# A change to a kernel

A Trainium2 kernel in Tile. Each change is traced through the code before it is run; then its result is given, and at the end why.

## The inputs

From the reference program:

~~~python
kernel_name = 'mk_seq_preln_d1_jaxref_r4_9ed6d1'
_drawn_inputs = setup_inputs
def setup_inputs(seed: int=0):
    np.random.seed(seed)
    _w = jnp.asarray
    def _L0_attn_setup():
        import jax, jax.numpy as jnp
        import numpy as np
        DIM = 256
        HEADS = 16
        DIM_HEAD = 64
        DIM_INNER = HEADS * DIM_HEAD
        def rms_norm(x, gamma):
            eps = 1e-12
            norm = jnp.maximum(jnp.linalg.norm(x, axis=-1, keepdims=True), eps)
            return x / norm * x.shape[-1] ** 0.5 * (gamma + 1.0)
        key = jax.random.key(seed)
        k1, k2, k3 = jax.random.split(key, 3)
        x = jax.random.normal(k1, (2, 512, DIM), dtype=jnp.float32)
        gamma = jnp.zeros((DIM,), dtype=jnp.float32)
        w_qkv = jax.random.normal(k2, (DIM, DIM_INNER * 3), dtype=jnp.float32) * DIM ** (-0.5)
        w_out = jax.random.normal(k3, (DIM_INNER, DIM), dtype=jnp.float32) * DIM_INNER ** (-0.5)
        return {'x': x, 'gamma': gamma, 'w_qkv': w_qkv, 'w_out': w_out}
    _L0_attn_in = _L0_attn_setup()
    def _L0_ffn_setup():
        import jax, jax.numpy as jnp
        import numpy as np
        NUM_EXPERTS = 8
        TOP_K = 2
        key = jax.random.key(seed)
        ks = jax.random.split(key, 4)
        B, S, H, F = (4, 1024, 256, 1024)
        x = jax.random.normal(ks[0], (B, S, H), dtype=jnp.float32)
        router_w = jax.random.normal(ks[1], (H, NUM_EXPERTS), dtype=jnp.float32) * 0.02
        w1 = jax.random.normal(ks[2], (H, F), dtype=jnp.float32) * 0.02
        b1 = jnp.zeros((F,), dtype=jnp.float32)
        w2 = jax.random.normal(ks[3], (F, H), dtype=jnp.float32) * 0.02
        b2 = jnp.zeros((H,), dtype=jnp.float32)
        return {'x': x, 'router_w': router_w, 'w1': w1, 'b1': b1, 'w2': w2, 'b2': b2}
    _L0_ffn_in = _L0_ffn_setup()
    _d = {'L0_attn_x': _L0_attn_in['x'], 'L0_attn_gamma': _L0_attn_in['gamma'], 'L0_attn_w_qkv': _L0_attn_in['w_qkv'], 'L0_attn_w_out': _L0_attn_in['w_out'], 'L0_ffn_router_w': _L0_ffn_in['router_w'], 'L0_ffn_w1': _L0_ffn_in['w1'], 'L0_ffn_b1': _L0_ffn_in['b1'], 'L0_ffn_w2': _L0_ffn_in['w2'], 'L0_ffn_b2': _L0_ffn_in['b2']}
    _x0 = _d['L0_attn_x']
    _d['L0_attn_x'] = jax.random.normal(jax.random.fold_in(jax.random.key(seed), 1), (8, 512, 256), dtype=_x0.dtype)
    del _x0
    return _d
def setup_inputs(seed=0):
    import zlib
    import numpy as np
    out = dict(_drawn_inputs(seed))
    spreads = {'L0_attn_gamma': (0.0, 0.416), 'L0_ffn_b1': (0.0, 0.1), 'L0_ffn_b2': (0.0, 0.1)}
    factors = {'L0_ffn_router_w': 8.0}
    for name, (base, spread) in spreads.items():
        noise = np.random.default_rng([zlib.crc32(name.encode()), seed]).standard_normal(out[name].shape)
        drawn = base * np.exp(spread * noise) if base else spread * noise
        out[name] = jnp.asarray(drawn.astype(out[name].dtype))
    for name, factor in factors.items():
        out[name] = (out[name] * factor).astype(out[name].dtype)
    return out
~~~

## The kernel

This version passes the check below. Parts that the changes do not touch are left out, as marked.

~~~python
from contextlib import ExitStack
from math import log
import concourse.bass as bass
import concourse.tile as tile
from concourse import mybir
from concourse.bass import ts
from concourse.masks import make_identity
from concourse._compat import with_exitstack
F32 = mybir.dt.float32
F32R = mybir.dt.float32r
F16 = mybir.dt.float16
U32 = mybir.dt.uint32
AF = mybir.ActivationFunctionType
ALU = mybir.AluOpType
AX = mybir.AxisListType
PSUM = bass.MemoryType.PSUM
DRAM = bass.MemoryType.DRAM
HEADS = 16
DH = 64
LN_EPS = 1e-5
NORM_EPS = 1e-12
P = 128
KEEP = False
# ... lines 24 to 40 stand in the diff
    def __init__(self, tc, engine, on=False):
        self.tc, self.engine, self.on, self.last = tc, engine, on, None
        self.behind = False
    def __getattr__(self, name):
        method = getattr(self.engine, name)
        def issue(*args, **kw):
            i = method(*args, **kw)
            if self.on or self.behind:
                if self.last is not None:
                    self.tc.add_manual_dep(
                        i.ins, self.last.name,
# ... lines 52 to 82 left out
):
    nc = Core(tc)
    nc.keep_order(True)
    B, S, D = x.shape
    INNER = HEADS * DH
    NE = router_w.shape[1]
    NF = w1.shape[1] // P
    NT = S // P
    NC = D // P
    NP = HEADS // 2
    NTA = B * NT
    const = ctx.enter_context(tc.tile_pool(name="const", bufs=1))
    stat = ctx.enter_context(tc.tile_pool(name="stat", bufs=1))
    tiny = ctx.enter_context(tc.tile_pool(name="tiny", bufs=3))
    stage = ctx.enter_context(tc.tile_pool(name="stage", bufs=6))
    dram = ctx.enter_context(tc.tile_pool(name="dram", bufs=1, space=DRAM))
# ... lines 99 to 101 left out
    def load_x(b, queues=(nc.sync,)):
        xs[b] = const.tile([P, NT, D], F32, tag="x", name=f"x{b}", bufs=2)
        for i, q in enumerate(queues):
            rows = ts(i, NT // len(queues))
            q.dma_start(out=xs[b][:, rows, :], in_=xr[b][:, rows, :])
    def staged(name, src, eng, shape=(NC, 512)):
        t = stage.tile([P, *shape], F32, tag="stage", name=name)
        eng.dma_start(out=t, in_=src)
        return t
    wqkv_r = w_qkv.rearrange("(c p) f -> p c f", p=P)
    load_x(0, (nc.sync, nc.scalar))
    gam = const.tile([P, NC], F32, name="gam")
    nc.sync.dma_start(out=gam, in_=gamma.rearrange("(c p) -> p c", p=P))
    raw = {}
    for name, off, eng in (
        ("q0", 0, nc.scalar), ("k0", INNER, nc.sync), ("v0", 2 * INNER, nc.sync),
        ("v1", 2 * INNER + 512, nc.sync), ("q1", 512, nc.sync), ("k1", INNER + 512, nc.sync),
    ):
        raw[name] = staged(f"w_{name}", wqkv_r[:, :, off : off + 512], eng)
    load_x(1)
    w_r = const.tile([P, NC, NE], F32, name="w_r")
    b_1 = const.tile([P, NF], F32, name="b_1")
    b_2 = const.tile([P, D], F32, name="b_2")
    def load_small():
        nc.sync.dma_start(out=w_r, in_=router_w.rearrange("(c p) e -> p c e", p=P))
        nc.sync.dma_start(out=b_1, in_=b1.rearrange("(c p) -> p c", p=P))
        nc.sync.dma_start(out=b_2, in_=b2.partition_broadcast(P))
    ident = const.tile([P, P], F32, name="ident")
    make_identity(tc.nc, ident)
    halves = const.tile([P, 2, NT], F32, name="halves")
    nc.vector.memset(halves[:, 0, :], -0.5)
    nc.vector.memset(halves[:, 1, :], 0.5)
    ones = const.tile([P, P], F32R, name="ones")
# ... lines 135 to 142 stand in the diff
    def split(hi, lo, src, eng):
        nc.scalar.copy(hi, src)
        return lambda: eng.tensor_tensor(lo, src, hi.bitcast(F32), ALU.subtract)
    def part_qk(n, half, c):
        hs, cs = slice(half * 8, half * 8 + 8), ts("qk".index(n), DH)
        src = raw[f"{n}{half}"].rearrange("p c (h e) -> p c h e", e=DH)[:, c]
        return wqk[0][:, c, hs, cs], wqk[1][:, c, hs, cs], src
    x2d = [dram.tile([P, NT, D], F32, tag=f"x2_{b}", name=f"x2_{b}") for b in range(B)]
    yTd = [dram.tile([P, NC, 2, S], F32, tag=f"yT_{b}", name=f"yT_{b}") for b in range(B)]
# ... lines 152 to 172 stand in the diff
        def square_wv(c, j):
            if j not in wsq:
                wsq[j] = stage.tile([P, NC, 512], F32R, tag="stage", name=f"wsq{j}")
            nc.scalar.activation(
                wsq[j][:, c, :], raw[f"v{j}"][:, c, :], AF.Square, scale=gam1[:, c : c + 1]
            )
        def sum_wv(j):
            pn = bank(f"pn{j}")
            for i in range(4):
                for c in range(NC):
                    nc.tensor.matmul(
                        pn[:, 2 * i : 2 * i + 2], wsq[j][:, c, ts(i, P)], ones[:, 0:2],
# ... lines 185 to 187 left out
        def find_scales(j, pn):
# ... lines 189 to 193 left out
            v.tensor_scalar(u, u, 3, None, ALU.add)
            v.tensor_scalar(u, u, 1, None, ALU.logical_shift_right)
            s = stat.tile([P, 4], U32, name=f"s_{j}")
            v.tensor_scalar(s, u, -1, 202, ALU.mult, ALU.add)
            si = stat.tile([P, 4], U32, name=f"si_{j}")
            v.tensor_scalar(si, u, 52, None, ALU.add)
# ... lines 200 to 203 left out
        def place_scales(j):
            diag[j] = stage.tile([P, 4, P], F32R, tag="stage", name=f"dg{j}")
            for i in range(4):
                nc.scalar.activation(
                    diag[j][:, i, :], ident, AF.Copy, scale=scales[j][0][:, i : i + 1]
                )
        def spread_scales(j):
            ps = bank(f"ps{j}")
            for i in range(4):
                nc.tensor.matmul(ps[:, ts(i, P)], ones, diag[j][:, i, :], start=True, stop=True)
            return None, lambda: [scale_wv(c, j, ps) for c in range(NC)]
        def scale_wv(c, j, ps):
            rv = raw[f"v{j}"][:, c, :]
            nc.vector.tensor_tensor(rv, rv, ps, ALU.mult)
        def split_wv(c, j, eng):
            cols = ts(j, 512)
            return split(wv[0][:, c, cols], wv[1][:, c, cols], raw[f"v{j}"][:, c, :], eng)
        raw_o = {}
        def load_wo(j):
            wo_r = w_out.rearrange("(c p) d -> p c d", p=P)
            raw_o[j] = staged(f"w_o{j}", wo_r[:, ts(j, 4), :], nc.sync, (4, D))
        def split_wo(k):
            t = raw_o[k // 4][:, k % 4, :]
            nc.vector.tensor_scalar(t, t, scales[k // 4][1][:, k % 4 : k % 4 + 1], None, ALU.mult)
            return split(wo[0][:, k, :], wo[1][:, k, :], t, nc.vector)
        def split_wr():
            hi, lo = wr[:, :, 0:NE], wr[:, :, NE : 2 * NE]
            return split(hi, lo, w_r, nc.vector)
        norm1, norm2 = {}, {}
        def new_norm(norm, b, tag):
            norm[b] = [tiny.tile([P, NT], F32, tag=f"{n}{tag}", name=n) for n in ("nm", "ssq")]
        def square(nm, ssq, xt, t):
            sq = e_p.tile([P, D], F32, tag="e", name="sq")
            c = slice(t, t + 1)
            nc.scalar.activation(sq, xt[:, t, :], AF.Square, bias=nm[:, c], accum_out=ssq[:, c])
        def sums1(b, ts_):
# ... lines 240 to 242 left out
            nc.vector.tensor_reduce(nm, xs[b][:, ts_, :], AX.X, ALU.add)
            nc.vector.tensor_scalar_mul(nm, nm, -1.0 / D)
        def scale1(b):
            ssq = norm1[b][1]
            t = tiny.tile([P, 2, NT], F32, tag="pow1", name="pow1")
            nc.vector.tensor_scalar(t[:, 0, :], ssq, 1.0 / D, LN_EPS, ALU.mult, ALU.add)
# ... lines 249 to 258 left out
        def scale1_product(b):
            norm, rstd = norm1[b][2:]
            nc.vector.scalar_tensor_tensor(norm, rstd, float(D) ** 0.5, norm, ALU.mult, ALU.mult)
        SCALE1 = (scale1, scale1_length, scale1_floor, scale1_invert, scale1_product)
        xn = {}
        def normalize(norm, b, t, tag):
            if t == 0:
                xn[tag, b] = work.tile([P, NT, D], F32, tag="xn", name=f"{tag}{b}")
            nm, _, sc = norm[b][:3]
            c = slice(t, t + 1)
            nc.vector.tensor_scalar(
                xn[tag, b][:, t, :], xs[b][:, t, :], nm[:, c], sc[:, c], ALU.add, ALU.mult
            )
        def transpose_x(b, c):
            if c == 0:
                xnT[b] = work.tile([P, NC, 2, S], F32R, tag="xnT", name=f"xnT{b}")
            pt = bank("pt")
            for t in range(NT):
                nc.tensor.transpose(pt[:, ts(t, P)], xn["x", b][:, t, ts(c, P)], ident)
            g = gam1[:, c : c + 1]
            hi, lo = xnT[b][:, c, 0, :], xnT[b][:, c, 1, :]
            return (
                lambda: nc.scalar.activation(hi, pt, AF.Copy, scale=g),
                lambda: nc.vector.scalar_tensor_tensor(
                    lo, pt, g, hi.bitcast(F32), ALU.mult, ALU.subtract
                ),
            )
        PARTS = ((0, 0), (1, 0), (0, 1))
        def make_v(b, t, j):
            pm = bank("pv")
            k = 0
            for c in range(NC):
                for i, m in PARTS:
                    nc.tensor.matmul(
                        pm, xnT[b][:, c, i, ts(t, P)], wv[m][:, c, ts(j, 512)],
# ... lines 294 to 300 stand in the diff
                lambda: nc.vector.tensor_tensor(
                    vt[:, :, DH + 2 : VW], src, vt[:, :, 0:DH], ALU.subtract
                ),
            )
        def qkv(g):
            b, h = divmod(g, HEADS)
            pm = bank("pqk")
            k = 0
            for c in range(NC):
                for i, m in PARTS:
                    nc.tensor.matmul(
                        pm, wqk[m][:, c, h, :], xnT[b][:, c, i, :],
                        start=(k == 0), stop=(k == 3 * NC - 1),
# ... lines 314 to 388 stand in the diff
                O[g // 2] = o_p.tile([P, NT, P], F32, tag="O", name=f"O{g // 2}")
            nc.vector.tensor_tensor(
                O[g // 2][:, :, ts(h % 2, DH)], po.pop(g)[:, :, 0:DH],
                rden.to_broadcast([P, NT, DH]), ALU.mult,
            )
        def transpose_o(p):
            pt = bank("pot")
            for t in range(NT):
                nc.tensor.transpose(pt[:, ts(t, P)], O[p][:, t, :], ident)
            O.pop(p)
            OT[p] = stage.tile([P, 2, S], F32R, tag="stage", name=f"OT{p}")
            hi, lo = OT[p][:, 0, :], OT[p][:, 1, :]
            return (
                lambda: nc.scalar.copy(hi, pt),
                lambda: nc.vector.tensor_tensor(lo, pt, hi.bitcast(F32), ALU.subtract),
            )
        def project(b, half, t):
            pm = bank("pp")
            k = 0
            for p in range(half * NP // 2, (half + 1) * NP // 2):
                o = OT[b * NP + p]
                for i, m in PARTS:
                    nc.tensor.matmul(
                        pm[:, :D], o[:, i, ts(t, P)], wo[m][:, p, :],
                        start=(k == 0), stop=(k == 3 * NP // 2 - 1),
                    )
                    k += 1
            xt = xs[b][:, t, :]
            if half == 0:
                return None, lambda: nc.vector.tensor_tensor(xt, pm[:, :D], xt, ALU.add)
            if t == 0:
                new_norm(norm2, b, 2)
            nm = norm2[b][0][:, t : t + 1]
            def add():
                nc.vector.scalar_tensor_tensor(
                    xt, pm[:, :D], 1.0, xt, ALU.mult, ALU.add, accum_out=nm
                )
                nc.sync.dma_start(out=x2d[b][:, t, :], in_=xt)
                nc.vector.tensor_scalar_mul(nm, nm, -1.0 / D)
            return None, add
        def square1(b, t):
            square(*norm1[b][:2], xs[b], t)
        def square2(b, t):
            square(*norm2[b][:2], xs[b], t)
        def scale2(b):
            t = tiny.tile([P, NT], F32, tag="pow2", name="pow2")
            nc.vector.tensor_scalar(t, norm2[b][1], 1.0 / D, LN_EPS, ALU.mult, ALU.add)
            nc.gpsimd.tensor_tensor(t, t, halves[:, 0, :], ALU.pow)
            norm2[b].append(t)
        yTs, lgT = {}, {}
        def transpose_y(b, c):
            py = bank("py")
            for t in range(NT):
                nc.tensor.transpose(py[:, ts(t, P)], xn["y", b][:, t, ts(c, P)], ident)
            yT = stage.tile([P, 2, S], F32R, tag="stage", name=f"yT{b}_{c}")
            yTs[b, c] = yT
            hi, lo = yT[:, 0, :], yT[:, 1, :]
            def high():
                nc.scalar.copy(hi, py)
                nc.sync.dma_start(out=yTd[b][:, c, 0], in_=hi.bitcast(F32))
            def low():
                nc.vector.tensor_tensor(lo, py, hi.bitcast(F32), ALU.subtract)
                nc.sync.dma_start(out=yTd[b][:, c, 1], in_=lo.bitcast(F32))
            return high, low
        def router_logits(b):
            pl = bank("pl")
            for c in range(NC):
                yT = yTs.pop((b, c))
                nc.tensor.matmul(
                    pl[0 : 2 * NE, :], wr[:, c, :], yT[:, 0, :],
                    start=(c == 0), stop=False, skip_group_check=True,
                )
                nc.tensor.matmul(
                    pl[0:NE, :], wr[:, c, 0:NE], yT[:, 1, :],
                    start=False, stop=(c == NC - 1), skip_group_check=True,
                )
            lgT[b] = e_p.tile([2 * NE, S], F32, tag="e", name="lgT")
            return lambda: nc.scalar.copy(lgT[b], pl[0 : 2 * NE, :]), None
        def transpose_logits(b):
            pr = bank("pr")
            for t in range(NT):
                nc.tensor.transpose(
                    pr[:, ts(t, 2 * NE)], lgT[b][:, ts(t, P)], ident[0 : 2 * NE, 0 : 2 * NE]
                )
            lg = tiny.tile([P, NT, 2 * NE], F32, tag="lg", name="lg")
# ... lines 474 to 476 left out
        def route(b):
            prob = tiny.tile([P, NT, NE], F32, tag="prob", name="prob")
            one = tiny.tile([P, NT, 1], F32, tag="one", name="one")
            best = tiny.tile([P, NT, 8], F32, tag="best", name="best")
# ... lines 481 to 484 left out
            return [
                lambda: v.tensor_tensor(
                    prob, lgs[b][:, :, 0:NE], lgs[b][:, :, NE : 2 * NE], ALU.add
                ),
                lambda: v.tensor_reduce(one, prob, AX.X, ALU.max),
                lambda: v.tensor_tensor(prob, prob, ones8, ALU.subtract),
                lambda: nc.scalar.activation(prob, prob, AF.Exp),
                lambda: v.tensor_reduce(one, prob, AX.X, ALU.add),
                lambda: v.reciprocal(one, one),
                lambda: v.tensor_tensor(prob, prob, ones8, ALU.mult),
                lambda: [best_of(t) for t in range(NT)],
                lambda: v.tensor_reduce(one, tops, AX.X, ALU.add),
                lambda: v.reciprocal(one, one),
                lambda: v.tensor_tensor(tops, tops, one.to_broadcast([P, NT, 2]), ALU.mult),
                lambda: v.tensor_reduce(comb[:, b, :], tops, AX.X, ALU.add),
            ]
        def both(fn, *args):
# ... lines 502 to 515 stand in the diff
            square(*norm1[0], xs[0], t)
        nc.vector.tensor_scalar_add(gam1, gam, 1.0)
        scale1(0)
        lows = [split(*part_qk("q", 0, c), nc.vector) for c in range(NC)]
        lows += [split(*part_qk("k", 0, c), nc.gpsimd) for c in range(NC)]
        for low in lows:
            low()
        for fn in SCALE1[1:]:
            fn(0)
        for t in range(NT):
            normalize(norm1, 0, t, "x")
        for c in range(NC):
            square_wv(c, 0)
        parts = [transpose_x(0, c) for c in range(NC)]
        for high, _ in parts:
            high()
# ... lines 532 to 579 stand in the diff
        def at(slot, pos, fn, *args):
            units.setdefault((slot, pos), []).append((fn, args))
        bits = ([], [])
        def bit(row, slot, fn, *args):
            bits[row].append((slot, fn, args))
        held = []
        def take(s, n=1):
            last = held[:]
            held.clear()
            for row in bits:
                for _ in range(n):
                    if row and row[0][0] <= s:
                        _, fn, args = row.pop(0)
                        nc.vector.behind, nc.scalar.behind = BV, BA
                        rest = fn(*args)
                        nc.vector.behind = nc.scalar.behind = False
                        if rest:
                            held.append(rest)
            for rest in last:
                rest()
        routes = {}
        def route_step(b, k):
            if k == 0:
                routes[b] = route(b)
            routes[b][k]()
        NH = B * HEADS
# ... lines 606 to 618 stand in the diff
                for t, slot in enumerate(SECOND):
                    at(s0 + 16 + slot // 1, "ab"[slot % 1 > 0], project, b, 1, t)
                    bit(1, s0 + 16 + slot + 0.5, square2, b, t)
                n = s0 + 16.5 + SECOND[-1]
                bit(1, n, scale2, b)
                for t in range(NT):
                    bit(1, n, normalize, norm2, b, t, "y")
                if b + 2 < B:
                    at(s0 + LB, "d", load_x, b + 2)
                for c in range(NC):
                    at(s0 + 16 + YT + c, "ba"[c], transpose_y, b, c)
                at(s0 + 16 + YT + 1, "b", router_logits, b)
                at(s0 + 16 + YT + 3, "a", transpose_logits, b)
                for k in range(12):
                    bit(1, s0 + 16 + RT, route_step, b, k)
                for t in range(NT if b else 0):
                    bit(0, s0 + SUMS[t], sums1, b + 1, slice(t, t + 1))
                    bit(0, s0 + SUMS[t], square1, b + 1, t)
                for fn in SCALE1:
                    bit(0, s0 + (SC if b else L1), fn, b + 1)
# ... lines 639 to 645 stand in the diff
                parts = fn(*args)
                if parts:
                    later.append(parts)
            return later
        def finish(later):
            for parts in later:
# ... lines 652 to 658 stand in the diff
                ffn_w[n] = const.tile(shape, F32R, tag=f"big{n - 1}", name=f"w{n}s")
            if n == 1:
                if j == 0:
                    ffn_raw[n] = work.tile([P, 2, NC, 512], F32, tag="xnT", name="w_1")
                t = ffn_raw[n][:, j]
                src = w1.rearrange("(c p) f -> p c f", p=P)[:, :, ts(j, 512)]
            else:
                pool, tag = ((const, "x"), (work, "xn"))[j]
                bufs = {"bufs": 2} if j == 0 else {}
                t = pool.tile([P, NT, D], F32, tag=tag, name=f"w_2{j}", **bufs)
                src = w2.rearrange("(c p) d -> p c d", p=P)[:, ts(j, 4), :]
            nc.sync.dma_start(out=t, in_=src)
            ffn_raw[n, j] = t
        def split_w(n, j, i, eng):
            w, t = ffn_w[n], ffn_raw[n, j]
            if n == 1:
                return split(w[:, 0, i, ts(j, 512)], w[:, 1, i, ts(j, 512)], t[:, i, :], eng)
            else:
                r, q = slice(4 * j + 2 * i, 4 * j + 2 * i + 2), slice(2 * i, 2 * i + 2)
                return split(w[:, 0, r, :], w[:, 1, r, :], t[:, q, :], eng)
        def both_w(*args):
            split_w(*args)()
        def load_y(b):
            yT[b] = []
            if b % 2:
                both_c = work.tile([P, NC, 2, S], F32R, tag="xnT", name=f"y_{b}")
            for c in range(NC):
                if b % 2:
                    t = both_c[:, c]
                else:
                    t = stage.tile([P, 2, S], F32R, tag="stage", name=f"y_{b}_{c}")
# ... lines 690 to 710 stand in the diff
                    nc.tensor.matmul(
                        ph, ffn_w[1][:, m, c, ts(f, P)], yT[b][c][:, i, :],
                        start=(k == 0), stop=(k == 3 * NC - 1),
                    )
                    k += 1
            h = e_p.tile([P, S], F32, tag="e", name="h")
            hi, lo = hs[b, f]
            def gelu():
                for dst in (h, hi):
                    nc.scalar.activation(dst, ph, AF.Gelu_apprx_tanh, bias=b_1[:, f : f + 1])
# ... lines 721 to 727 stand in the diff
                for i, m in PARTS:
                    nc.tensor.matmul(
                        pf[:, :D], hs[b, f][i][:, ts(t, P)], ffn_w[2][:, m, f, :],
                        start=(k == 0), stop=(k == 3 * NF - 1),
                    )
                    k += 1
            r = res[b][:, t, :]
            nc.vector.tensor_tensor(r, pf[:, :D], b_2, ALU.add)
            nc.vector.scalar_tensor_tensor(
                r, r, comb[:, b, t : t + 1], x2[b][:, t, :], ALU.mult, ALU.add
            )
            nc.sync.dma_start(out=outr[b][:, t, :], in_=r)
        for j in range(2):
            at(NH - 4, "d", load_w, 1, j)
            at(NH - 4, "d", load_w, 2, j)
        for n in (1, 2):
            for j in range(2):
                for i in range(2):
                    if n == 1:
                        bit(1, NH - 2 + j * 0.5, split_w, n, j, i, nc.vector)
        at(NH - 1, "d", load_y, 0)
        for c in range(NC):
            bit(0, 0, split, *part_qk("q", 1, c), nc.vector)
            bit(0, 0, split, *part_qk("k", 1, c), nc.gpsimd)
        bit(0, 4, split_wr)
        at(S1, "b", sum_wv, 1)
        bit(1, S1 + 1.1, place_scales, 1)
        at(S1 + 1, "b", spread_scales, 1)
        for c in range(NC):
            bit(1, S1 + 2.1, split_wv, c, 1, (nc.vector, nc.gpsimd)[c])
        for j in range(2):
            at(LW + LV * j, "d", load_wo, j)
        at(3, "d", load_small)
        for k in range(NP):
# ... lines 762 to 830 stand in the diff
        take(NH + 9)
        b = B - 1
        tail = []
        for t in range(NT):
            tail += [(both_w, 2, t // 2, t % 2, nc.vector), (both, project, b, 1, t)]
        tail += [(square2, b, t) for t in range(NT)] + [(scale2, b), None, None]
        tail += [(normalize, norm2, b, t, "y") for t in range(NT)] + [None, None]
        for c in range(NC):
            tail += [(both, transpose_y, b, c), None]
        tail += [(both, router_logits, b), None, None, (both, transpose_logits, b), None]
# ... lines 841 to 843 left out
        both(transpose_o, NH // 2 - 1)
        finish([first_rows])
        def step(fn, *args):
            fn(*args)
            if tail:
                item = tail.pop(0)
# ... lines 850 to 868 left out
def kernel(**inputs):
# ... lines 870 to 884 left out
    for i, (shape, dtype) in enumerate(_OUTS):
        dt = _mybir.dt.from_np(_np.dtype(dtype))
        args.append(nc.dram_tensor(f"out_{i}_dram", shape, dt, kind="ExternalOutput").ap())
# ... lines 888 to 890 left out
    got = tuple(r.results[0][f"out_{i}_dram"] for i in range(len(_OUTS)))
    return got[0]
~~~

## The check

Each version is built for the chip and then run in the instruction-level simulator with its race detector on. The run must end, and the outputs must be finite and agree with the reference within bounds. A version can fail by a data race, a semaphore race, a deadlock, NaN or inf, wrong values, a read of memory that it has not written, or a refusal by the build. The simulator fills memory that was never written with NaN and refuses most reads of bytes that still belong to an earlier tile. Tile gives a tile its slot at its first write; tiles of one tag take their slots in the order in which the code first writes them, while other ready work may be reordered; a deadlock over slots is found when the kernel is built.

## Change 1, to the kernel above

~~~diff
--- before.py
+++ after.py
@@ -24,17 +24,30 @@
 PIN = 127
 FREE = 3
 V1 = 4
+SPLIT = 1
+CP = 3
+CQ = lambda nc: nc.sync
+PVD = 2
+EB, SB, TB = 4, 2, 2
+PW = (2, 2, 2, 2)
+X = PVD - 2
+PIPE = 0
+HL = 1
+TT = (1, 1)
 WARM = 40
-KEEPS = (False, False, False, False)
+KEEPS = (True,) * 4
 BV, BA = False, False
-FIRST, LAST_FIRST, SECOND = (9.5, 10.5, 11.5, 12), (12.5, 13.5, 14, 14.5), (2, 3.5, 4, 5.5)
-V_LOW, V_HIGH = (-2.5, -1.5, -1, 0), (1.5, 6, 7, 8)
-YT = 7
-SUMS, SC, NX, RT = (8, 8.5, 9, 9.5), 10, 11, 11.5
+FIRST, LAST_FIRST, SECOND = (10.5, 11.5, 12.5, 13), (13.5, 14.5, 15, 15.5), (3, 4.5, 5, 6.5)
+V_LOW, V_HIGH = (-1.5, -0.5, 0, 1), (2.5, 7, 8, 9)
+V_FIRST = (0, 0.5, 1.5, 2)
+YT = 8 + X
+SUMS, SC, NX, RT = (9, 9.5, 10, 10.5), 11, 12, 12.5 + X
+FIRST, LAST_FIRST, SECOND = ([v + X for v in r] for r in (FIRST, LAST_FIRST, SECOND))
+TX = 13
 L1 = 5
 S1 = 0
-LX, LW, LV, LB, F2 = 6, 4, 1, 22, 5
-RING = 4
+LX, LW, LV, LB, F2 = 6, 4, 1, 23 + X, 5
+RING = 3
 SHIFT = 10
 VW = 130
 class Ordered:
@@ -135,8 +148,6 @@
     nc.vector.memset(ones.bitcast(F32), 1.0)
     gam1 = const.tile([P, NC], F32, name="gam1")
     first = const.tile([P, 1], F32, name="first")
-    cold = const.tile([P, 256], F16, name="cold")
-    nc.gpsimd.memset(cold, 0.0)
     nc.scalar.activation(first, ones[:, 0:1].bitcast(F32), AF.Exp)
     wqk = [const.tile([P, NC, HEADS, P], F32R, tag=f"big{i}", name=f"wqk{i}") for i in range(2)]
     wr = const.tile([P, NC, 2 * NE], F32R, name="wr")
@@ -152,21 +163,19 @@
     comb = stat.tile([P, B, NT], F32, name="comb")
     with ExitStack() as att:
         work = att.enter_context(tc.tile_pool(name="work", bufs=1))
-        e_p = att.enter_context(tc.tile_pool(name="e", bufs=4))
+        e_p = att.enter_context(tc.tile_pool(name="e", bufs=EB))
         hl_p = att.enter_context(tc.tile_pool(name="hl", bufs=2))
         o_p = att.enter_context(tc.tile_pool(name="o", bufs=2))
-        ps_a = att.enter_context(tc.tile_pool(name="ps_a", bufs=2, space=PSUM))
-        ps_s = att.enter_context(tc.tile_pool(name="ps_s", bufs=2, space=PSUM))
+        ps_s = att.enter_context(tc.tile_pool(name="ps_s", bufs=4, space=PSUM))
         ps_o = att.enter_context(tc.tile_pool(name="ps_o", bufs=1, space=PSUM))
         ps_m = att.enter_context(tc.tile_pool(name="ps_m", bufs=3, space=PSUM))
         def ring(name):
             return [work.tile([P, S], F32R, tag=f"{name}{r}", name=f"{name}{r}") for r in range(RING)]
-        KK, QQ, K1, QL = ring("KK"), ring("QQ"), ring("K1"), ring("QL")
-        VT = [work.tile([P, HEADS, VW], F16, tag=f"VT{r}", name=f"VT{r}") for r in range(2 * NT)]
+        QH, QL, KK = ring("QH"), ring("QL"), ring("KK")
+        VT = [work.tile([P, HEADS, VW], F16, tag=f"VT{r}", name=f"VT{r}") for r in range(NT)]
         wv = [work.tile([P, NC, INNER], F32R, tag=f"wv{i}", name=f"wv{i}") for i in range(2)]
         wo = [work.tile([P, NP, D], F32R, tag=f"wo{i}", name=f"wo{i}") for i in range(2)]
-        MX = [work.tile([P, 32], F32, tag=f"MX{r}", name=f"MX{r}") for r in range(3)]
-        xnT, O, OT, po, hl = {}, {}, {}, {}, {}
+        xnT, O, OT, po, hl, hT = {}, {}, {}, {}, {}, {}
         def bank(name):
             return ps_m.tile([P, S], F32, tag="pm", name=name)
         scales, wsq = {}, {}
@@ -294,7 +303,7 @@
                         start=(k == 0), stop=(k == 3 * NC - 1),
                     )
                     k += 1
-            vt = VT[(b % 2) * NT + t][:, 8 * j : 8 * j + 8, :]
+            vt = VT[t][:, 8 * j : 8 * j + 8, :]
             src = pm.rearrange("p (h e) -> p h e", e=DH)
             return (
                 lambda: nc.scalar.copy(vt[:, :, 0:DH], src),
@@ -314,75 +323,67 @@
                     )
                     k += 1
             r = g % RING
-            kk, qq, k1, ql = KK[r], QQ[r], K1[r], QL[r]
+            qh, ql, kk = QH[r], QL[r], KK[r]
             def copy(dst, src):
-                nc.sync.dma_start(out=dst.bitcast(F32), in_=src.bitcast(F32))
+                CQ(nc).dma_start(out=dst.bitcast(F32), in_=src.bitcast(F32))
             def high():
-                nc.scalar.copy(kk, pm)
-                copy(qq[0:DH, :], kk[0:DH, :])
-                copy(qq[DH:P, :], kk[0:DH, :])
-                copy(k1[0:DH, :], kk[DH:P, :])
+                nc.scalar.copy(qh, pm)
             def low():
-                nc.vector.tensor_tensor(ql, pm, kk.bitcast(F32), ALU.subtract)
-                copy(kk[0:DH, :], ql[DH:P, :])
-            return high, low
-        def find_max(g, t):
-            r = g % RING
-            pa = ps_a.tile([P, S], F32, tag="pa", name="pa")
-            if g < 2:
-                q, k = QQ[r][0:DH], K1[r][0:DH, :]
-            else:
-                q, k = QQ[r], KK[r]
-            nc.tensor.matmul(pa, q[:, ts(t, P)], k, start=True, stop=True)
-            mx = MX[g % len(MX)]
-            return lambda: nc.vector.tensor_reduce(
-                mx[:, t : t + 1], pa, AX.X, ALU.max, negate=True
-            )
-        def place_max(g):
-            mt = tiny.tile([32, P], F32, tag="mt", name=f"mt{g}")
-            for i in range(4):
-                nc.vector.transpose(mt[:, ts(i, 32)], MX[g % len(MX)][ts(i, 32), :])
-            nc.vector.tensor_scalar_add(mt[0:NT, :], mt[0:NT, :], SHIFT * log(2.0) * DH**0.5)
-            dst = QL[g % RING][DH : DH + 1, :].bitcast(F32)
-            nc.sync.dma_start(out=dst.rearrange("o (t q) -> o t q", t=NT), in_=mt[0:NT, :])
-        def scores(g, c):
+                for dst, half in ((ql[0:DH], slice(0, DH)), (kk[DH:P], slice(DH, P))):
+                    nc.vector.tensor_tensor(dst, pm[half], qh[half].bitcast(F32), ALU.subtract)
+            def place():
+                copy(kk[0:DH, :], qh[DH:P, :])
+                copy(qh[DH:P, :], qh[0:DH, :])
+            return high, low, place
+        def scores(g, t):
             r = g % RING
             ps = ps_s.tile([P, S], F32, tag="ps", name="ps")
-            nc.tensor.matmul(ps, KK[r][:, ts(c, P)], QQ[r], start=True, stop=False)
-            nc.tensor.matmul(
-                ps, K1[r][0 : DH + 1, ts(c, P)], QL[r][0 : DH + 1, :], start=False, stop=True
+            for i, q in enumerate((QH[r], QL[r])):
+                nc.tensor.matmul(ps, q[:, ts(t, P)], KK[r], start=(i == 0), stop=(i == 1))
+            if t == 0:
+                hl[g] = [
+                    hl_p.tile([P, NT, S], F16, tag=f"e{i}", name=f"e{i}_{g}", bufs=SB) for i in range(2)
+                ]
+            hi, lo = hl[g][0][:, t, :], hl[g][1][:, t, :]
+            e = e_p.tile([P, S], F32, tag="e", name="e")
+            mx = tiny.tile([P, 1], F32, tag="mx", name="mx", bufs=6)
+            def top():
+                nc.vector.tensor_reduce(mx, ps, AX.X, ALU.max, negate=True)
+                nc.vector.tensor_scalar(mx, mx, DH**-0.5, SHIFT * log(2.0), ALU.mult, ALU.add)
+            def exp():
+                nc.scalar.activation(e, ps, AF.Exp, bias=mx, scale=DH**-0.5)
+            def high():
+                nc.scalar.copy(hi, e)
+            return top, exp, high, lambda eng: eng.tensor_tensor(lo, e, hi, ALU.subtract)
+        def turn(g, i, n, k):
+            if g not in hT:
+                hT[g] = [
+                    hl_p.tile([P, NT, NT, P], F16, tag=f"t{i}", name=f"t{i}_{g}", bufs=TB) for i in range(2)
+                ]
+            rows = ts(k, NT // n)
+            nc.sync.dma_start(
+                out=hT[g][i][:, rows].rearrange("p t c q -> p (t c) q"),
+                in_=hl[g][i][:, rows].rearrange("p t s -> p (t s)"),
+                transpose=True,
             )
-            if c == 0:
-                hl[g] = [
-                    hl_p.tile([P, NT, S], F16, tag=f"e{i}", name=f"e{i}_{g}") for i in range(2)
-                ]
-            hi, lo = hl[g][0][:, c, :], hl[g][1][:, c, :]
-            e = e_p.tile([P, S], F32, tag="e", name="e")
-            def exp():
-                nc.scalar.activation(e, ps, AF.Exp, scale=DH**-0.5)
-                nc.scalar.activation(hi, ps, AF.Exp, scale=DH**-0.5)
-            return exp, lambda eng: eng.tensor_tensor(lo, e, hi, ALU.subtract)
         def weigh(g, c):
             b, h = divmod(g, HEADS)
             if c == 0:
-                tt = e_p.tile([P, NT, P], F16, tag="e", name=f"tt{g}")
-                nc.sync.dma_start(out=tt, in_=hl[g][0][:, 0, :], transpose=True)
-            if c == 0:
                 po[g] = ps_o.tile([P, NT, P], F32, tag="po", name=f"po{g}")
-            hi, lo = hl[g]
-            v = VT[(b % 2) * NT + c][:, h, :]
+            hi, lo = hT[g]
+            v = VT[c][:, h, :]
             for t in range(NT):
                 last = c == NT - 1 and t == NT - 1
                 for a, w, n in ((hi, v[:, 0 : DH + 1], DH + 1), (hi, v[:, DH + 2 : VW], DH),
                                 (lo, v[:, 0 : DH + 1], DH + 1)):
                     nc.tensor.matmul(
-                        po[g][:, t, 0:n], a[:, c, ts(t, P)], w,
+                        po[g][:, t, 0:n], a[:, t, c, :], w,
                         start=(c == 0 and t == 0 and a is hi and n == DH + 1),
                         stop=(last and a is lo), skip_group_check=True,
                     )
         def divide(g):
             h = g % HEADS
-            hl.pop(g)
+            hl.pop(g), hT.pop(g)
             rden = tiny.tile([P, NT, 1], F32, tag="rden", name="rden")
             nc.vector.reciprocal(rden, po[g][:, :, DH : DH + 1])
             if h % 2 == 0:
@@ -502,14 +503,14 @@
             for part in fn(*args):
                 if part is not None:
                     part()
+        cold = e_p.tile([P, 256], F16, tag="e", name="cold")
+        nc.gpsimd.memset(cold, 0.0)
         warm = bank("warm")
         for i in range(WARM):
             nc.tensor.matmul(warm[:, 0:256], cold[:, 0:P], cold, start=True, stop=True)
-        for r in range(len(MX)):
-            nc.gpsimd.memset(MX[r], 0.0)
         for r in range(RING):
-            nc.gpsimd.memset(K1[r][DH : DH + 1, :].bitcast(F32), 1.0)
-        for r in range(2 * NT):
+            nc.gpsimd.memset(QL[r][DH:P, :].bitcast(F32), 0.0)
+        for r in range(NT):
             nc.gpsimd.memset(VT[r][:, :, DH : DH + 2], 1.0)
         for t in range(NT):
             sums1(0, slice(t, t + 1))
@@ -532,48 +533,25 @@
         for _, low in parts:
             low()
         _, scales0 = sum_wv(0)
-        high0, low0 = qkv(0)
+        high0, low0, place0 = qkv(0)
         scales0()
         for t in range(NT):
             sums1(1, slice(t, t + 1))
-        high1, low1 = qkv(1)
+        high1, low1, place1 = qkv(1)
         high0()
+        low0()
+        place0()
         place_scales(0)
-        low0()
         _, scale0 = spread_scales(0)
         high1()
+        low1()
+        place1()
         for t in range(NT):
             square1(1, t)
-        high2, low2 = qkv(2)
-        low1()
         scale0()
         lows = [split_wv(c, 0, (nc.vector, nc.gpsimd)[c]) for c in range(NC)]
         for low in lows:
             low()
-        maxes = [find_max(0, t) for t in range(2)]
-        v0 = make_v(0, 0, 0)
-        high2()
-        maxes[0]()
-        maxes[1]()
-        maxes = [find_max(0, t) for t in range(2, NT)]
-        v1 = make_v(0, 1, 0)
-        v0[0]()
-        maxes[0]()
-        maxes[1]()
-        place_max(0)
-        low2()
-        v0[1]()
-        max0 = find_max(1, 0)
-        v2 = make_v(0, 2, 0)
-        v1[0]()
-        max0()
-        v1[1]()
-        max1 = find_max(1, 1)
-        v3 = make_v(0, 3, 0)
-        v2[0]()
-        max1()
-        v2[1]()
-        max3 = find_max(1, 2)
         for c in range(NC):
             square_wv(c, 1)
         units = {}
@@ -606,13 +584,12 @@
         for b in range(B):
             s0 = b * HEADS
             for p in range(NP - (b == B - 1)):
-                at(s0 + 2 * p + 3, "a", transpose_o, b * NP + p)
+                at(s0 + 2 * p + 4 + X, "a", transpose_o, b * NP + p)
             for t, slot in enumerate(FIRST if b < B - 1 else LAST_FIRST):
                 at(s0 + slot // 1, "ab"[slot % 1 > 0], project, b, 0, t)
             for t in range(NT):
-                if b > 0:
-                    slot = V_LOW[t]
-                    at(s0 + slot // 1, "ab"[slot % 1 > 0], make_v, b, t, 0)
+                slot = V_LOW[t] if b else V_FIRST[t]
+                at(s0 + slot // 1, "ab"[slot % 1 > 0], make_v, b, t, 0)
                 slot = V_HIGH[t] if b else V1 + t + 0.5
                 at(s0 + slot // 1, "ab"[slot % 1 > 0], make_v, b, t, 1)
             if b + 1 < B:
@@ -639,7 +616,7 @@
                 for t in range(NT):
                     bit(0, s0 + (NX if b else L1), normalize, norm1, b + 1, t, "x")
                 for c in range(NC):
-                    at(s0 + 12, "ab"[c], transpose_x, b + 1, c)
+                    at(s0 + TX, "ab"[c], transpose_x, b + 1, c)
         def run(slot, pos):
             later = []
             for fn, args in units.pop((slot, pos), []):
@@ -652,7 +629,7 @@
                 for part in parts:
                     if part is not None:
                         part()
-        yT, x2, hs, res, ffn_w, ffn_raw = {}, {}, {}, {}, {}, {}
+        yT, x2, hs, res, ffn_w, ffn_raw, wide = {}, {}, {}, {}, {}, {}, {}
         def load_w(n, j):
             if n not in ffn_w:
                 shape = [P, 2, NC, NF * P] if n == 1 else [P, 2, NF, D]
@@ -690,21 +667,30 @@
                 nc.sync.dma_start(out=t.bitcast(F32), in_=yTd[b][:, c])
                 yT[b].append(t)
         def load_x2(b):
-            x2[b] = hl_p.tile([P, NT, D], F32, tag="e0", name=f"x2s_{b}")
+            x2[b] = hl_p.tile([P, NT, D], F32, tag="e0", name=f"x2s_{b}", bufs=SB)
             nc.sync.dma_start(out=x2[b], in_=x2d[b])
         def expand(b, f):
-            if f < NT:
-                t = work.tile([P, 2, S], F32R, tag=f"VT{b % 2 * NT + f}", name=f"h{b}_{f}")
+            if f < NT and b % 2:
+                if f % 2 == 0:
+                    wide[b, f // 2] = work.tile(
+                        [P, 2, 2, S], F32R, tag=f"wv{f // 2}", name=f"h{b}_{f}"
+                    )
+                t = wide[b, f // 2][:, f % 2]
+                hs[b, f] = t[:, 0, :], t[:, 1, :]
+            elif f < NT:
+                t = work.tile([P, 2, S], F32R, tag=f"VT{f}", name=f"h{b}_{f}")
                 hs[b, f] = t[:, 0, :], t[:, 1, :]
             else:
-                hs[b, f] = tuple(
-                    work.tile([P, S], F32R, tag=f"{n}{f - NT}", name=f"{n}{b}_{f}")
-                    for n in (("KK", "QQ"), ("K1", "QL"))[b % 2]
-                )
-            if f % 2 == 0:
-                ph = ps_s.tile([P, S], F32, tag="ps", name="ph")
-            else:
-                ph = ps_a.tile([P, S], F32, tag="pa", name="ph")
+                t = f - NT
+                if b % 2:
+                    both_h = hl_p.tile([P, 2, S], F32R, tag=f"t{t % 2}", name=f"h{b}_{f}", bufs=TB)
+                    hs[b, f] = both_h[:, 0, :], both_h[:, 1, :]
+                else:
+                    tags = (f"QH{t}", f"QL{t}") if t < RING else ("KK0", "KK1")
+                    hs[b, f] = tuple(
+                        work.tile([P, S], F32R, tag=n, name=f"{n}_{b}_{f}") for n in tags
+                    )
+            ph = ps_s.tile([P, S], F32, tag="ps", name="ph")
             k = 0
             for c in range(NC):
                 for i, m in PARTS:
@@ -721,7 +707,7 @@
             return gelu, lambda: nc.vector.tensor_tensor(lo, h, hi.bitcast(F32), ALU.subtract)
         def contract(b, t):
             if t == 0:
-                res[b] = hl_p.tile([P, NT, D], F32, tag="e1", name=f"res{b}")
+                res[b] = hl_p.tile([P, NT, D], F32, tag="e1", name=f"res{b}", bufs=SB)
             pf = bank("pf")
             k = 0
             for f in range(NF):
@@ -762,69 +748,76 @@
             bit(0, F2, split_wo, k)
         for row in bits:
             row.sort(key=lambda item: item[0])
-        before = [v3]
-        for s in range(NH + 1):
+        tiles, later, before, place_qk = {}, [], [], None
+        def begin(n):
+            if n < NT * NH:
+                tiles[n] = scores(*divmod(n, NT))
+        def top(n):
+            if n in tiles:
+                tiles[n][0]()
+        def end(n):
+            if n in tiles:
+                tiles[n][1]()
+            n -= HL
+            if n in tiles:
+                _, _, high, low = tiles.pop(n)
+                high()
+                low(nc.vector if n >= NT * NH - 2 else nc.gpsimd)
+        def pv(s, p):
+            if s >= PVD:
+                for c in range(NT):
+                    if PW[c] == p:
+                        weigh(s - PVD, c)
+                if p == PW[3]:
+                    divide(s - PVD)
+        for s in range(NH + PVD):
             if s == FREE:
                 nc.vector.on, nc.scalar.on, nc.gpsimd.on, nc.sync.on = KEEPS
             if s == PIN:
                 nc.keep_order(True)
-            live = 0 <= s < NH
-            ahead = 0 <= s + 2 < NH
-            if live:
-                exp0, low0 = scores(s, 0)
-                exp1, low1 = scores(s, 1)
-            if max3:
-                max3()
+            n = NT * s
+            more = s + 2 < NH
+            def turns(p):
+                if 0 < s <= NH:
+                    for i in range(2):
+                        if TT[i] == p:
+                            turn(s - 1, i, 1, 0)
+            begin(n)
+            top(n)
+            end(n - 1)
+            if more:
+                high_qk, low_qk, place_qk = qkv(s + 2)
+            turns(0)
             finish(before)
-            if live:
-                exp0()
-            if s + 1 < NH:
-                max0 = find_max(s + 1, 3)
-            more = 1 < s + 3 < NH
-            if more:
-                high_qk, low_qk = qkv(s + 3)
-            if s + 1 < NH:
-                max0()
-                place_max(s + 1)
+            pv(s, 0)
             take(s + 0.0)
-            if live:
-                exp1()
-            if live:
-                low0(nc.gpsimd)
-                low1(nc.vector if s == NH - 1 else nc.gpsimd)
-                exp2, low2 = scores(s, 2)
-            take(s + 0.2)
-            later = run(s, "a")
-            if ahead:
-                max1 = find_max(s + 2, 0)
+            begin(n + 1)
+            top(n + 1)
+            end(n)
             if more:
                 high_qk()
-            if ahead:
-                max1()
+                low_qk()
+            turns(1)
             if more:
-                low_qk()
-            if live:
-                exp2()
-                low2(nc.gpsimd)
-                exp3, low3 = scores(s, 3)
+                place_qk()
+            later = run(s, "a")
+            pv(s, 1)
+            take(s + 0.2)
+            begin(n + 2)
+            top(n + 2)
+            end(n + 1)
+            turns(2)
             finish(later)
-            if ahead:
-                max2 = find_max(s + 2, 1)
-            if 0 <= s - 1 < NH:
-                for c in range(NT):
-                    weigh(s - 1, c)
-            if live:
-                exp3()
-                low3(nc.vector if s == NH - 1 else nc.gpsimd)
-            if ahead:
-                max2()
+            pv(s, 2)
             take(s + 0.5)
+            begin(n + 3)
+            top(n + 3)
+            end(n + 2)
+            turns(3)
+            before = run(s, "b")
+            pv(s, 3)
+            run(s, "d")
             take(s + 0.5)
-            run(s, "d")
-            before = run(s, "b")
-            if 0 <= s - 1 < NH:
-                divide(s - 1)
-            max3 = find_max(s + 2, 2) if ahead else None
             take(s + 0.7)
         finish(before)
         take(NH + 9, 99)
~~~

### Trace

1. The hunks, in diff order.
 - Constants: `RING` 3, `PVD` 2 (so `X` = 0), `HL` 1, `TT` (1, 1), `PW` all 2, `TX` 13, `KEEPS` all True, and shifted slots.
 - `cold` moves into tag "e".
 - Pools: `ps_a` goes and `ps_s` gets 4 banks. Rings become `QH`, `QL`, `KK`. `VT` drops from 8 tiles to 4. `MX` goes and `hT` appears.
 - `make_v` indexes `VT[t]`.
 - `qkv` gains `place`. `find_max` and `place_max` go. `scores` now has queries on partitions, with a per-row max. `turn` transposes hl into hT by DMA, and `weigh` reads hT.
 - Prologue: new memsets, and qkv(0) and qkv(1) only.
 - Schedule: `transpose_o`, `make_v` and `transpose_x` take new slots.
 - FFN: `expand` takes the tags VT, wv, t0/t1, QH/QL and KK0/KK1.
 - Main loop: rewritten around `begin`, `top`, `end`, `turns` and `pv`.

2. Space. PSUM is 4 + 1 + 3 = 8 banks; `po` is 4·128·4 = 2048 B, one bank. In SBUF the rings fall from 16 to 9 tiles of 2 KiB, and VT loses 4 tiles of 4160 B. hT adds 2 tags × 2 × 4 KiB = 16 KiB. The net is a decrease. `wide` is 2·2·512·4 = 8 KiB, equal to a wv tile (2·1024·4), and `both_h` at 4 KiB equals an hT tile. Space closes.

3. Do the operands of `scores` hold the right halves? `high` puts q in rows 0:64 and k in rows 64:128 of `qh`. `low` writes q-low to `ql[0:DH]` and k-low to `kk[DH:P]`; each instruction has one PSUM and one SBUF input. `place` copies k-high to `kk[0:DH]`, then q-high over `qh[DH:P]`. `memset(QL[r][DH:P, :]..., 0.0)` covers the remaining rows for r = 0..2. The products are qh·kh + qh·kl + ql·kh. `low` is traced before `place`, so it reads k-high before the overwrite, and Tile orders that WAR. The bytes are complete.

4. Ring reuse. Slot s traces `qkv(s + 2)` into (s+2)%3 = (s-1)%3. Head s-1's last `begin` was in slot s-1, so its matmuls are earlier readers. For s = 0, qkv(2) uses ring 2, untouched by any head so far.

5. Softmax. `top` gives -max·0.125 + 10·ln 2, so e is at most 1024, inside fp16. Bias `mx` is a [P,1] operand. `lo` is taken on GpSimd from SBUF only. The numbers agree with `weigh`, whose ones column divides the scale out.

6. Is hl finished when `turn` reads it? In slot s, `end(n - 1)` does exp for tile 4s-1 and high/low for 4s-2. `end(n)` then does high/low for 4s-1, and `turns(1)` follows. At s = 64 that gives tiles 254 and 255; at s = NH = 128, `end(511)` and `end(512)` drain 510 and 511. All four rows are written. The transpose sends block (t, c) to `hT[:, t, c, q]` with keys on partitions, as `weigh` reads it through `a[:, t, c, :]`. Dtype is fp16, destination is SBUF, issuer is sync, which the Trainium skill's DMA page allows; every transpose shown uses that single stream.

7. Slots of hl and hT. hl[s] is first written in `end(4s+1)`, and turn(s-2), traced in slot s-1, released the old tile. hT[s-1] is written in slot s, and hT[s-3] was last read by pv(s-1, 2). Two buffers suffice.

8. VT is now shared between batches. Low halves for b > 0 run at s0-2 "b", s0-1 "b", s0 "a", s0+1 "a". The old heads 0..7 end in slot s0-7, and new head 0 is weighed at s0+2. High halves run at s0+2 "b" and s0+7..9 "a". The old head 15 ends in slot s0+1, and new head 8 is weighed at s0+10, after `finish(later)`. For b = 0, slots 0a, 0b, 1b and 2a precede pv(2, 2). Nothing is overwritten early.

9. xnT has one slot (work, bufs=1). Does `transpose_x` at TX = 13 overwrite it too soon? In slot 13, qkv(15) is traced before `run(13, "a")`, and the make_v calls of batch 0 are over. The first write to xnT1 therefore follows every reader of xnT0.

10. Is xnT1 complete when qkv first reads it? `at(s0 + TX, "ab"[c], transpose_x, b + 1, c)` puts c = 0 at (13, "a") and c = 1 at (13, "b"). `transpose_x` issues only PE transposes; the SBUF writes are the two returned lambdas. For c = 0, `finish(later)` in slot 13 calls them. For c = 1, `before = run(s, "b")` keeps them for slot 14.

11. Slot 14 by hand: `begin(56)`, `top(56)`, `end(55)`, then `if more: high_qk, low_qk, place_qk = qkv(s + 2)`, which is qkv(16). divmod(16, 16) gives b = 1, h = 0, so its c = 1 matmuls take `xnT[b][:, c, i, :]` from xnT1. Only afterwards come `turns(0)` and `finish(before)`, which hold the writes of `xnT1[:, 1, 0]` and `xnT1[:, 1, 1]`.

12. Could anything else write those bytes first? `take` runs bits, and `transpose_x` is not a bit; the prologue transposes only batch 0. Could Tile reorder the write ahead? It follows traced dependencies, and here the read precedes the write, so the write becomes a WAR behind the matmul. The removed loop called `finish(before)` before its `qkv(s + 3)`, which made a "b" placement sufficient one slot ahead; the new order lacks that. So the c = 1 half of the xnT1 slot still holds xnT0's bytes when the qkv(16) matmuls read it.

13. Remaining places. `cold` in tag "e" is memset before the warm matmuls. `weigh` starts the bank once, at c = 0, t = 0, and po is divided before the next head. In `expand`, t = 3 takes KK0 and KK1, each S wide, the shape of the ring tiles. No cycle appears in the printed order: the pending lambdas wait on matmuls that do not need them.

14. Forecast. The read in step 11 is fixed by trace order and occurs at the first batch boundary on every schedule. The bytes belong to the earlier tile, which the simulator refuses before any wrong value could reach the comparison. Nothing found earlier in the run fails.

Verdict before the run: it reads memory that it has not written, or goes out of bounds (chance of passing: 4 in 100).

### Result

The version read memory that it had not written, or went out of bounds.

~~~text
RuntimeError: Attempt to read data for sbuf tensor xnT1_1971 (id: 260) accessed memory that's potentially conflicting with
  - xnT0_255 (line 283, id: 54)
~~~

## Trying a fix

Steps 9 to 12 found this fault: "xnT1_1971" is the tile that qkv(16) reads, and "xnT0_255" still owns its c = 1 half. Both transposes must be evacuated after qkv(15), in slot 13, and before slot 14; lowering `TX` would miss the first bound.

~~~diff
--- before.py
+++ after.py
@@ -617,5 +617,5 @@
                     bit(0, s0 + (NX if b else L1), normalize, norm1, b + 1, t, "x")
                 for c in range(NC):
-                    at(s0 + TX, "ab"[c], transpose_x, b + 1, c)
+                    at(s0 + TX, "a", transpose_x, b + 1, c)
         def run(slot, pos):
             later = []
~~~

`finish(later)` in slot 13 now writes all of xnT1, after qkv(15) and before qkv(16), and likewise for every later batch. The new risk is PSUM: `run(13, "a")` holds `project(b, 0, 3)` and two transposes, three pending banks against the three of `ps_m`, while earlier banks already have their readers traced. The normalize bits end in slot 12. A second fault in the rewritten loop or the FFN part remains possible. Chance of passing: 80 in 100.

The patched version passed the check.

The run confirms the patch and shows that the three banks of `ps_m` suffice; the patched version was not run on a chip. It cures the fault and gives up the spread of the two transposes over "a" and "b". "must be evacuated ... before slot 14" is too strict: `finish(before)` ahead of `qkv(s + 2)` would also do. "The normalize bits end in slot 12" is false for batch 1: by `L1 = 5` they end in slot 6.

## Why change 1 failed

Most reads of bytes that still belong to an earlier tile are refused: that rule comes from the check. The order of the trace decides which read sees which write. The original loop called `finish(before)` ahead of its `qkv`, so a write left pending at position "b" was traced before the next slot's reads.

By the code a chip would be harmed too: Tile orders the late write behind the matmuls, so head 16 would mix batch 0's c = 1 columns into its q and k, with nothing to stop it (not run).

The trace in hindsight. The forecast was right. Steps 10 to 12 decided it. Step 5 has one slip: `low(nc.vector if n >= NT * NH - 2 else nc.gpsimd)` puts `lo` of the last two tiles, 510 and 511, on the Vector engine, not on GpSimd; it does no harm, since both operands are in SBUF. Recounted: 4·14 = 56 for `begin(56)`, divmod(16, 16) = (1, 0), ring tiles 16 to 9, VT 16·130·2 = 4160 B, hT 2·2·4 KiB = 16 KiB. The message names no half of the tile; that it is the c = 1 half, as step 12 says, follows from the code. The first run got through the build, which settled space and slot cycles (steps 2 and 13) for that version, but it stopped before the later heads. The patched version ran to the end and passed, which bears out steps 7 and 8 on the reuse of hl, hT and VT as far as the check reaches.

To carry over. When a loop is rewritten around deferred write lambdas, run the first batch boundary by hand and check that the call which performs each pending write is traced before the first read of those bytes in the new tile, and not merely that its compute unit was placed in an earlier slot.
